# A change to a kernel

A Trainium2 kernel in Tile for eight cores. Each change is traced through the code before it is run; then its result is given, and at the end why.

## The inputs

From the reference program:

~~~python
kernel_name = 'mk_xattn_seq_d2_seqx_r4_4d7997'
~~~

The reference program's inputs, by name, type and shape, before any split over the cores:

~~~text
x: bfloat16 [64, 128, 256]
ctx_1024: bfloat16 [64, 128, 256]
L0_xattn_ln_q_g: bfloat16 [256]
L0_xattn_ln_q_b: bfloat16 [256]
L0_xattn_ln_k_g: bfloat16 [256]
L0_xattn_ln_k_b: bfloat16 [256]
L0_xattn_ln_v_g: bfloat16 [256]
L0_xattn_ln_v_b: bfloat16 [256]
L0_xattn_Wq: bfloat16 [16, 64, 256]
L0_xattn_Wk: bfloat16 [16, 64, 256]
L0_xattn_Wv: bfloat16 [16, 64, 256]
L0_xattn_fc_w: bfloat16 [256, 1024]
L0_xattn_fc_b: bfloat16 [256]
L0_xattn_rel_bias: bfloat16 [1023]
L0_xattn_ln2_g: bfloat16 [256]
L0_xattn_ln2_b: bfloat16 [256]
L0_xattn_W1: bfloat16 [1024, 256]
L0_xattn_b1: bfloat16 [1024]
L0_xattn_W2: bfloat16 [256, 1024]
L0_xattn_b2: bfloat16 [256]
L1_xattn_Wq: bfloat16 [256, 256]
L1_xattn_bq: bfloat16 [256]
L1_xattn_Wk: bfloat16 [256, 16]
L1_xattn_bk: bfloat16 [16]
L1_xattn_Wv: bfloat16 [256, 16]
L1_xattn_bv: bfloat16 [16]
L1_xattn_Wo: bfloat16 [256, 256]
L1_xattn_bo: bfloat16 [256]
L1_xattn_Wg: bfloat16 [512, 256]
L1_xattn_bg: bfloat16 [256]
L1_xattn_rms_w: bfloat16 [256]
~~~

## The kernel

This version passes the check below. Parts that the changes do not touch are left out, as marked.

~~~python
import concourse.bass as bass
from concourse import mybir
from concourse.masks import make_identity
from contextlib import ExitStack
BF = mybir.dt.bfloat16
F32 = mybir.dt.float32
AF = mybir.ActivationFunctionType
OP = mybir.AluOpType
AX = mybir.AxisListType
NB = 8
D = 256
SHIFT0 = 30.0
SHIFT1 = 30.0
RL_LO = 2.0 ** -100
RL_HI = 2.0 ** 70
PREFIX0 = "L0_xattn_"
PREFIX1 = "L1_xattn_"
LAT = 0.18
SAME = 0.10
TABLE_LOAD = 1.28
def input_shard_spec():
    cores = ("core_a", "core_b", "hbm")
    return {"x": (cores, None, None), "ctx_1024": (cores, None, None)}
def dram_ap(t, offset, ap):
    return bass.AP(t, offset, ap)
def bcast_mid(ap, n):
# ... lines 27 to 29 left out
class Buf:
    def __init__(self, pool, shape, dtype, name, tag=None, bufs=1):
        self.args = (pool, shape, dtype, name, tag or name, bufs)
        self.tag, self.bufs = (id(pool), tag or name), bufs
        self.users, self.t = [], None
    def alloc(self):
        pool, shape, dtype, name, tag, bufs = self.args
        self.t = pool.tile(shape, dtype, name=name, tag=tag, bufs=bufs)
    def __getitem__(self, ix):
        return self.t[ix]
class Op:
    __slots__ = ("alts", "prio", "phase", "deps", "nsucc", "bufs", "eng", "end", "order", "table", "slack", "succ", "left")
class Plan:
    def __init__(self):
        self.ops, self.writers, self.phase = [], {}, 0
    def have(self, token, at):
        o = Op()
        o.alts, o.prio, o.phase, o.deps, o.bufs = [], 0, 0, [], []
        o.eng, o.end, o.order, o.table, o.slack = "DMA", at, -1, None, 0
        self.writers.setdefault(token, []).append(o)
    def add(self, alts, r=(), w=(), prio=0.0, table=None, slack=0.0, phase=None):
        o = Op()
        o.alts, o.prio, o.table, o.phase, o.slack = alts, prio, table, phase, slack
        o.deps = []
        for t in r:
            assert t in self.writers, t
            o.deps += [d for d in self.writers[t] if d not in o.deps]
        for t in w:
            self.writers.setdefault(t, []).append(o)
        o.bufs = []
        for t in list(r) + list(w):
            b = t[0] if isinstance(t, tuple) else t
            if isinstance(b, Buf) and b not in o.bufs:
                o.bufs.append(b)
                b.users.append(o)
        o.eng = o.end = o.order = None
        self.ops.append(o)
        return o
    def run(self):
        free, table = {}, [None]
        live = {}
        for o in self.ops:
            o.succ, o.left = [], 0
        for o in self.ops:
            for d in o.deps:
                if d.order is None:
# ... lines 76 to 81 left out
        ready = [o for o in self.ops if o.left == 0]
        n, order = 0, []
        allocated = set()
        while n < len(self.ops):
            cur = min((p for p, c in phases.items() if c), default=None)
            cands = []
            for o in ready:
                if o.phase is not None and o.phase != cur:
                    continue
                at, ok = 0.0, True
                for b in o.bufs:
                    if id(b) in allocated:
                        continue
                    lst = live.get(b.tag, ())
                    if len(lst) >= b.bufs:
                        for u in lst[-b.bufs].users:
                            if u.order is None:
                                ok = False
                                break
                            at = max(at, u.end + LAT)
                    if not ok:
                        break
                if not ok:
# ... lines 105 to 138 left out
            for s in o.succ:
                s.left -= 1
                if s.left == 0:
                    ready.append(s)
            order.append((o, best[4]))
            n += 1
        for o, alt in order:
            for b in o.bufs:
                if b.t is None:
                    b.alloc()
            alt[2]()
        return max(o.end for o in self.ops)
def forward(tc, ins, out, ok_out, safe):
    nc = tc.nc
    I0 = {k[len(PREFIX0):]: v for k, v in ins.items() if k.startswith(PREFIX0)}
    I1 = {k[len(PREFIX1):]: v for k, v in ins.items() if k.startswith(PREFIX1)}
    V, S, G, PE = nc.vector, nc.scalar, nc.gpsimd, nc.tensor
    with (
# ... lines 157 to 162 left out
    ):
        P = Plan()
        def mm():
            return Buf(pp, [128, 512], F32, "mm", "mm", 4)
        def mmb():
            return Buf(pp, [128, 1024], BF, "mmb", "mm", 4)
        def sc():
            return Buf(pp, [128, 2, 4, 128], F32, "sc", "sc", 2)
        def cbuf(shape, name, dtype=BF, tag=None):
            return Buf(cp, shape, dtype, name, tag)
        def wbuf(shape, name, dtype=BF, tag=None):
            return Buf(wp, shape, dtype, name, tag)
        def rbuf(shape, name, dtype=BF, bufs=3):
            return Buf(rp, shape, dtype, name, None, bufs)
        ident = cp.tile([128, 128], BF, name="ident")
        make_identity(nc, ident[:])
        nhalf = cp.tile([128, 8], F32, name="nhalf")
        G.memset(nhalf[:], -0.5)
        P.have("ident", 0.5)
        def ld(eng, shape, src, name, at, tag=None):
            b = Buf(cp, shape, BF, name, tag)
            b.alloc()
            eng.dma_start(out=b.t[:], in_=src)
            P.have(b, at)
            return b
        xs = cp.tile([128, NB, D], BF, name="xs")
        cs = cp.tile([128, NB, D], BF, name="cs")
        ctx_r = ins["ctx_1024"].rearrange("b t d -> t b d")
        x_r = ins["x"].rearrange("b t d -> t b d")
        vec_at = {}
        def load_vecs(eng, specs, name, at):
            n = sum(k for _, _, k in specs)
            rows = Buf(cp, [n, 128], BF, name + "_r")
            rows.alloc()
            cols = cbuf([128, n], name, F32)
            r = 0
            for vn, src, k in specs:
                eng.dma_start(out=rows.t[r:r + k, :], in_=src.rearrange("(k p) -> k p", p=128))
                vec_at[vn] = (cols, r)
                r += k
            P.have(rows, at)
            return rows, cols, n
        def vec(name, k):
            cols, r = vec_at[name]
            return cols.t[:, r + k:r + k + 1]
        def nat(src2d, name, tag, at):
            if not safe:
                b = Buf(cp, [128, 2, 1024], BF, name + "T", "T" + name)
                b.alloc()
                for k in range(2):
                    nc.sync.dma_start_transpose(out=b.t[:, k, :], in_=src2d[:, k * 128:(k + 1) * 128])
                    P.have((b, k), at)
                return b
            return ld(nc.sync, [128, 8, D], src2d.rearrange("(j p) d -> p j d", p=128), name, at, tag)
        def nat2(src2d, name, tag, at):
            if not safe:
                b = Buf(cp, [128, 8, D], BF, name + "T", "T" + name)
                b.alloc()
                for k in range(8):
                    nc.sync.dma_start_transpose(out=b.t[:, k, :], in_=src2d[:, k * 128:(k + 1) * 128])
                for h in range(2):
                    P.have((b, h), at)
                return b
            return ld(nc.sync, [128, 2, 1024], src2d.rearrange("(j p) d -> p j d", p=128), name, at, tag)
        def row(src, name, at, n=D):
            return ld(nc.sync, [128, n], dram_ap(src, 0, [[0, 128], [1, n]]), name, at)
        vecA = load_vecs(nc.scalar, (
            ("qg", I0["ln_q_g"], 2), ("qb", I0["ln_q_b"], 2), ("kg", I0["ln_k_g"], 2),
            ("vg", I0["ln_v_g"], 2), ("vb", I0["ln_v_b"], 2)), "vecA", 6.5)
        nc.sync.dma_start(out=xs[:, 0:4], in_=x_r[:, 0:4])
        P.have(("xs", 0), 2.6)
        wq_n = nat(I0["Wq"].rearrange("h e d -> (h e) d"), "wq_n", "N0", 4.3)
        nc.sync.dma_start(out=cs[:, 0:4], in_=ctx_r[:, 0:4])
        P.have(("cs", 0), 5.0)
        wk_n = nat(I0["Wk"].rearrange("h e d -> (h e) d"), "wk_n", "N1", 6.7)
        brel = ld(nc.scalar, [128, 128], dram_ap(I0["rel_bias"], 384, [[1, 128], [1, 128]]), "brel", 8.0)
        wv_n = nat(I0["Wv"].rearrange("h e d -> (h e) d"), "wv_n", "N2", 8.5)
        nc.sync.dma_start(out=xs[:, 4:8], in_=x_r[:, 4:8])
        P.have(("xs", 1), 9.4)
        nc.sync.dma_start(out=cs[:, 4:8], in_=ctx_r[:, 4:8])
        P.have(("cs", 1), 10.2)
        fc_n = nat2(I0["fc_w"], "fc_n", "N3", 11.9)
        w1_n = nat(I0["W1"], "w1_n", "N4", 13.5)
        w2_n = nat2(I0["W2"], "w2_n", "N5", 15.0)
        fcb_r = row(I0["fc_b"], "fcb_r", 15.2)
        b2_r = row(I0["b2"], "b2_r", 15.4)
        vecB = load_vecs(nc.sync, (
            ("hg", I0["ln2_g"], 2), ("hb", I0["ln2_b"], 2), ("b1", I0["b1"], 8),
            ("bq", I1["bq"], 2), ("bo", I1["bo"], 2)), "vecB", 19.0)
        L = {}
        for nm, key, k, n in (("wq1", "Wq", 2, D), ("wk1", "Wk", 2, 16), ("wv1", "Wv", 2, 16),
                              ("wo1", "Wo", 2, D), ("wg1", "Wg", 4, D)):
            L[nm] = ld(nc.sync, [128, k, n], I1[key].rearrange("(k p) e -> p k e", p=128), nm, 21.0)
        wq1, wk1, wv1, wo1, wg1 = (L[k] for k in ("wq1", "wk1", "wv1", "wo1", "wg1"))
        bg_row = ld(nc.sync, [1, D], dram_ap(I1["bg"], 0, [[D, 1], [1, D]]), "bg_row", 22.0)
        bo_r = row(I1["bo"], "bo_r", 23.0)
        rms_r = row(I1["rms_w"], "rms_r", 23.0)
        bv_r = row(I1["bv"], "bv_r", 23.0, 16)
        def pe(cost, fn, r, w, prio):
            P.add([("P", cost, fn)], r, w, prio)
        def dve(cost, fn, r, w, prio):
            P.add([("V", cost, fn)], r, w, prio)
        def pool(cost, fn, r, w, prio):
            P.add([("G", cost, fn)], r, w, prio)
        def act(cost, fn, r, w, prio, table=None, phase=None):
            P.add([("S", cost, fn)], r, w, prio, table, phase=phase)
        def evac(n, bf, o, i, r, w, prio, pen_s=0.0):
            P.add([("V", 0.07 + n * (0.00052 if bf else 0.00104), lambda: V.tensor_copy(o(), i())),
                   ("S", 0.07 + n * 0.00083, lambda: S.copy(o(), i()), pen_s)], r, w, prio)
        def affine(o, i, sc_, b_, r, w, prio, n=512):
# ... lines 273 to 282 left out
        def rstd(var, n, eps, name, r, w, prio):
            def fn():
                ve = rp.tile([128, n], F32, name=name + "_ve")
                G.tensor_scalar(out=ve[:], in0=var(), scalar1=eps, scalar2=None, op0=OP.add)
                G.tensor_tensor(out=w.t[:], in0=ve[:], in1=nhalf[:, 0:n], op=OP.pow)
# ... lines 288 to 300 left out
        for b in range(NB):
            pool(0.08, lambda b=b: G.memset(vh[b].t[:, :, 64:65], 1.0), [], [(vh[b], 1)], -8)
        cent, mask1 = cbuf([128, 128], "cent", F32), cbuf([128, 128], "mask1")
        ones_row, v1 = cbuf([1, 128], "ones_row"), wbuf([128, NB, 17], "v1")
        bo_h, wo_h = cbuf([128, D], "bo_h"), cbuf([128, 2, D], "wo_h")
        wk_eo = [cbuf([128, 2, 128], "wkE"), cbuf([128, 2, 128], "wkO")]
        neg1 = cbuf([128, 128], "neg1", F32)
        CL = 30
        def mk_cent():
# ... lines 310 to 321 left out
        for w_, o_ in zip(wk_eo, (0, 16)):
            pool(0.3, lambda w_=w_: G.memset(w_.t[:], 0.0), [], [(w_, 0)], CL)
            for k in range(2):
                pool(0.2, lambda w_=w_, o_=o_, k=k: G.tensor_copy(
                    w_.t[:, k, :].rearrange("p (g c) -> p g c", c=32)[:, :, o_:o_ + 16],
                    bcast_mid(wk1.t[:, k, :], 4)), [wk1, (w_, 0)], [w_], CL)
        pool(0.85, lambda: G.tensor_scalar(out=bo_h.t[:], in0=bo_r.t[:], scalar1=0.5, scalar2=None, op0=OP.mult),
             [bo_r], [bo_h], CL)
        pool(1.5, lambda: G.tensor_scalar(out=wo_h.t[:], in0=wo1.t[:], scalar1=0.5, scalar2=None, op0=OP.mult),
             [wo1], [wo_h], CL)
        if safe:
            pool(0.5, lambda: G.tensor_scalar(out=neg1.t[:], in0=mask1.t[:], scalar1=-1.0, scalar2=4e9,
                                              op0=OP.add, op1=OP.mult), [mask1], [neg1], CL)
        def transpose_nat(n_, name, prio):
            if not safe:
                return n_
            wt = cbuf([128, 2, 1024], name, tag="T" + n_.args[3])
            for k in range(2):
                ps = mmb()
                def fn(k=k, ps=ps):
                    for j in range(8):
                        PE.transpose(ps.t[:, j * 128:(j + 1) * 128], n_.t[:, j, k * 128:(k + 1) * 128], ident[:])
                pe(0.53, fn, ["ident", n_], [ps], prio)
                evac(1024, True, lambda k=k: wt.t[:, k, :], lambda ps=ps: ps.t[:], [ps], [(wt, k)], prio)
            return wt
        def transpose_nat2(n_, name, prio):
            if not safe:
                return n_
            wt = cbuf([128, 8, D], name, tag="T" + n_.args[3])
            for h in range(2):
                ps = mmb()
                def fn(h=h, ps=ps):
                    for kk in range(4):
                        for j in range(2):
                            k = h * 4 + kk
                            PE.transpose(ps.t[:, kk * 256 + j * 128: kk * 256 + (j + 1) * 128],
                                         n_.t[:, j, k * 128:(k + 1) * 128], ident[:])
# ... lines 359 to 361 left out
            return wt
        def both(b):
            return [(b, 0), (b, 1)]
        def A(b, off=0.0):
            return b + off
        PW = {"wq": -4, "wk": -3, "wv": -1, "fc": 0.8, "w1": 6.0, "w2": 6.5, "gate": 7.0}
        wqT = transpose_nat(wq_n, "wqT", PW["wq"])
        load_cols(vecA, -3.5)
        wkT = transpose_nat(wk_n, "wkT", PW["wk"])
        wvT = transpose_nat(wv_n, "wvT", PW["wv"])
        fcT = transpose_nat2(fc_n, "fcT", PW["fc"])
        w1T = transpose_nat(w1_n, "w1T", PW["w1"])
# ... lines 374 to 387 left out
        qnT, knT, vnT, cT, qT, kT, kE, kO, hT, x2T, q1T, ff = ({} for _ in range(12))
        def LNP(g):
            return -6 if g == 0 else 0.2
        for g in range(2):
            base = LNP(g)
            norm = {}
            for which, src in (("x", xs), ("c", cs)):
# ... lines 395 to 397 left out
                for i in range(4):
                    def st_fn(i=i, mv=mv, src=src, g=g):
                        st = rp.tile([128, 6], F32, name="st", bufs=4)
# ... lines 401 to 405 left out
                for i in range(4):
# ... lines 407 to 411 left out
                    P.add([("V", 0.26, ap(V)), ("G", 0.85, ap(G), 0.3)], [mv, rs, (which + "s", g)], [nb], wb + 0.1)
            def tr_tok(tiles, k, deps, prio):
                ps = mmb()
                def fn():
                    for i, t in enumerate(tiles()):
                        PE.transpose(ps.t[:, i * 128:(i + 1) * 128], t[:, k * 128:(k + 1) * 128], ident[:])
# ... lines 418 to 440 left out
                        def fn(ps=ps, wT=wT, srcT=srcT, g=g, m=m):
                            for k in range(2):
                                PE.matmul(ps.t[:], lhsT=wT.t[:, k, m * 128:(m + 1) * 128], rhs=srcT[g].t[:, k, :],
                                          start=(k == 0), stop=(k == 1))
# ... lines 445 to 451 left out
                    def fn(ps=ps, g=g, j=j, half=half):
                        for k in range(2):
                            PE.matmul(ps.t[:], lhsT=vnT[g].t[:, k, j * 128:(j + 1) * 128],
                                      rhs=wvT.t[:, k, half * 512:(half + 1) * 512], start=(k == 0), stop=(k == 1))
# ... lines 456 to 459 left out
        for g in range(2):
# ... lines 461 to 464 left out
                def fn(ps=ps, g=g, k=k):
                    for i in range(4):
                        PE.transpose(ps.t[:, i * 128:(i + 1) * 128], cs[:, 4 * g + i, k * 128:(k + 1) * 128], ident[:])
# ... lines 468 to 472 left out
                def fn(ps=ps, g=g, w_=w_):
                    for k in range(2):
                        PE.matmul(ps.t[:], lhsT=w_.t[:, k, :], rhs=cT[g].t[:, k, :], start=(k == 0), stop=(k == 1))
# ... lines 476 to 478 left out
            def fn(ps=ps, g=g):
                for j in range(4):
                    for k in range(2):
                        PE.matmul(ps.t[:, j * 16:(j + 1) * 16], lhsT=cT[g].t[:, k, j * 128:(j + 1) * 128],
                                  rhs=wv1.t[:, k, :], start=(k == 0), stop=(k == 1))
            pe(0.45, fn, both(cT[g]) + [wv1], [ps], pr)
            dve(0.14, lambda ps=ps, g=g: V.tensor_tensor(
                out=v1.t[:, 4 * g:4 * g + 4, 0:16], in0=ps.t[:, 0:64].rearrange("p (b e) -> p b e", e=16),
                in1=bcast_mid(bv_r.t[:], 4), op=OP.add), [ps, bv_r], [(v1, g)], pr)
        rl0 = wbuf([128, NB, 16], "rl0", F32)
        rl1 = wbuf([128, NB, 16], "rl1", F32)
        PB = 2 if safe else 3
        def safe_probs(ps, pt, half, bias, mul, deps, scale, prio):
            raw = rbuf([128, 8, 128], "raw", F32, 1)
            mx = rbuf([128, 8], "mx", F32, 1)
            pexp = rbuf([128, 8, 128], "pexp", BF, 1)
            tp = mmb()
            def fn():
                p8 = ps.t[:].rearrange("t a p s -> t (a p) s")
                if mul is not None:
                    V.tensor_tensor(out=raw.t[:], in0=p8, in1=bcast_mid(mul.t[:], 8), op=OP.mult)
                    p8 = raw.t[:]
                V.tensor_tensor(out=raw.t[:], in0=p8, in1=bcast_mid(bias.t[:], 8), op=OP.add)
                V.tensor_reduce(out=mx.t[:], in_=raw.t[:], op=OP.max, axis=AX.X)
                V.tensor_tensor(out=raw.t[:], in0=raw.t[:], in1=bcast_last(mx.t[:], 128), op=OP.subtract)
            dve(4.0, fn, [ps] + deps, [raw, mx], prio)
            act(1.0, lambda: S.activation(out=pexp.t[:], in_=raw.t[:], func=AF.Exp, scale=scale), [raw], [pexp], prio,
                "exp", 0 if bias is not neg1 else 2)
            def tr():
                for i in range(8):
                    PE.transpose(tp.t[:, i * 128:(i + 1) * 128], pexp.t[:, i, :], ident[:])
            pe(0.53, tr, [pexp, "ident"], [tp], prio)
            dve(0.6, lambda: V.tensor_copy(pt.t[:, half].rearrange("s a p t -> s (a p) t"),
                                           tp.t[:].rearrange("s (i t) -> s i t", t=128)), [tp], [(pt, half)], prio)
        def fast_probs(ps, pt, half, mul, scale, shift, prio, phase):
            def flat():
                return pt.t[:, half].rearrange("s a p t -> s (a p) t")
            act(0.905, lambda: S.activation(out=flat(), in_=ps.t[:].rearrange("s a p t -> s (a p) t"), func=AF.Exp,
                                            bias=-shift, scale=scale), [ps], [(pt, half)], prio, "exp", phase)
            def mul_on(E):
                return lambda: E.tensor_tensor(out=flat(), in0=flat(), in1=bcast_mid(mul.t[:], 8), op=OP.mult)
            P.add([("V", 0.60, mul_on(V)), ("G", 2.2, mul_on(G), 0.5)], [(pt, half), mul], [(pt, half)], prio + 0.05)
        hn = [wbuf([128, D], f"hn{b}") for b in range(NB)]
        x1b = [wbuf([128, D], f"x1b{b}", F32) for b in range(NB)]
        x2 = [wbuf([128, D], f"x2{b}") for b in range(NB)]
        GROUPS = ((0, 6), (6, 11), (11, 16))
        def attention0(b):
# ... lines 526 to 528 left out
            for half in range(2):
                ps = sc()
                pr = A(b, 0.5 * half)
                def fn(ps=ps, half=half):
                    for p in range(4):
                        for par in range(2):
                            rows = slice(par * 64, par * 64 + 64)
                            lt, rt = (qT, kT) if safe else (kT, qT)
                            PE.matmul(ps.t[:, par, p, :], lhsT=lt[g].t[rows, half * 4 + p, tok],
                                      rhs=rt[g].t[rows, half * 4 + p, tok], start=True, stop=True,
                                      tile_position=(par * 64, 0))
                ms = range(4 * half, 4 * half + 4)
                pe(0.45, fn, [(qT[g], m) for m in ms] + [(kT[g], m) for m in ms], [ps], pr - 0.4)
                if safe:
                    safe_probs(ps, pt, half, bias_ts, None, [bias_ts], 0.125, pr)
                else:
                    fast_probs(ps, pt, half, expB, 0.125, SHIFT0, pr - 0.1, 0)
            at = rbuf([128, 16, 64], "at", bufs=2)
            for gi, (h0, h1) in enumerate(GROUPS):
                po = mm()
                n = h1 - h0
                def fn(po=po, h0=h0, h1=h1):
                    for h in range(h0, h1):
                        pair, par = divmod(h, 2)
                        half, p = divmod(pair, 4)
                        PE.matmul(po.t[:, (h - h0) * 65:(h - h0 + 1) * 65], lhsT=pt.t[:, half, par, p, :],
                                  rhs=vh[b].t[:, h, :], start=True, stop=True)
# ... lines 556 to 567 left out
            def fn():
                for k in range(8):
                    PE.transpose(ps.t[:, k * 128:(k + 1) * 128],
                                 at.t[:, 2 * k:2 * k + 2, :].rearrange("t h e -> t (h e)"), ident[:])
# ... lines 572 to 585 left out
            def stats():
                st = rp.tile([128, 6], F32, name="st", bufs=4)
# ... lines 588 to 593 left out
            def norm_on(E):
                return lambda: E.tensor_scalar(out=hn[b].t[:], in0=x1.t[:], scalar1=mv.t[:, 0:1], scalar2=rs.t[:, 0:1],
                                               op0=OP.subtract, op1=OP.mult)
            P.add([("V", 0.33, norm_on(V)), ("G", 0.85, norm_on(G), 0.3)], [x1, mv, rs], [hn[b]], pr + 0.1)
        def ffn(g):
            pr = 9.5 + 1.5 * g
            hT[g] = wbuf([128, 2, 512], f"hT{g}", tag=f"qh{g}")
            ff[g] = wbuf([128, 8, 512], f"ff{g}", tag=f"qff{g}")
            x2T[g] = wbuf([128, 2, 512], f"x2T{g}", tag=f"kx{g}")
            q1T[g] = wbuf([128, 2, 512], f"q1T{g}", tag=f"vq{g}")
            bs = range(4 * g, 4 * g + 4)
            for k in range(2):
                ps = mmb()
                def fn(ps=ps, k=k):
                    for i, b in enumerate(bs):
                        PE.transpose(ps.t[:, i * 128:(i + 1) * 128], hn[b].t[:, k * 128:(k + 1) * 128], ident[:])
                pe(0.27, fn, [hn[b] for b in bs] + ["ident"], [ps], pr)
                affine(lambda k=k: hT[g].t[:, k, :], lambda ps=ps: ps.t[:, 0:512], ("hg", k), ("hb", k),
                       [ps, vecB[1]], [(hT[g], k)], pr)
            for m in range(8):
                ps = mm()
                def fn(ps=ps, m=m):
                    for k in range(2):
                        PE.matmul(ps.t[:], lhsT=w1T.t[:, k, m * 128:(m + 1) * 128], rhs=hT[g].t[:, k, :],
                                  start=(k == 0), stop=(k == 1))
                pe(0.53, fn, both(w1T) + both(hT[g]), [ps], pr + 0.1)
                act(0.59, lambda ps=ps, m=m: S.activation(out=ff[g].t[:, m, :], in_=ps.t[:], func=AF.Gelu,
                                                          bias=vec("b1", m)),
                    [ps, vecB[1]], [(ff[g], m)], pr + 0.1, "gelu", 1)
            for j, b in enumerate(bs):
                ps = mm()
                def fn(ps=ps, j=j):
                    for k in range(8):
                        PE.matmul(ps.t[:, 0:256], lhsT=ff[g].t[:, k, j * 128:(j + 1) * 128], rhs=w2T.t[:, k, :],
                                  start=(k == 0), stop=(k == 7))
                pe(1.05, fn, [(ff[g], m) for m in range(8)] + both(w2T), [ps], pr + 0.3)
                dve(0.34, lambda ps=ps, b=b: V.tensor_tensor(out=x2[b].t[:], in0=ps.t[:, 0:256], in1=x1b[b].t[:],
                                                             op=OP.add), [ps, x1b[b]], [x2[b]], pr + 0.3)
            for k in range(2):
                ps = mmb()
                def fn(ps=ps, k=k):
                    for i, b in enumerate(bs):
                        PE.transpose(ps.t[:, i * 128:(i + 1) * 128], x2[b].t[:, k * 128:(k + 1) * 128], ident[:])
                pe(0.27, fn, [x2[b] for b in bs] + ["ident"], [ps], pr + 0.4)
                evac(512, True, lambda k=k: x2T[g].t[:, k, :], lambda ps=ps: ps.t[:, 0:512], [ps], [(x2T[g], k)], pr + 0.4)
            for m in range(2):
                ps = mm()
                def fn(ps=ps, m=m):
                    for k in range(2):
                        PE.matmul(ps.t[:], lhsT=wq1.t[:, k, m * 128:(m + 1) * 128], rhs=x2T[g].t[:, k, :],
                                  start=(k == 0), stop=(k == 1))
                pe(0.53, fn, [wq1] + both(x2T[g]), [ps], pr + 0.5)
                P.add([("S", 0.59, lambda ps=ps, m=m: S.activation(out=q1T[g].t[:, m, :], in_=ps.t[:],
                                                                   func=AF.Identity, bias=vec("bq", m))),
                       ("V", 0.66, lambda ps=ps, m=m: V.tensor_scalar(
                           out=q1T[g].t[:, m, :], in0=ps.t[:], scalar1=vec("bq", m), scalar2=None, op0=OP.add))],
                      [ps, vecB[1]], [(q1T[g], m)], pr + 0.5)
        wga, gbias, woT = cbuf([128, 2, D], "wga"), cbuf([1, D], "gbias"), cbuf([128, 2, D], "woT")
        def gate_weights(pr):
            ps = mmb()
            def fn(ps=ps):
                for m in range(2):
                    for i in range(2):
                        PE.transpose(ps.t[:, m * 256 + i * 128:m * 256 + (i + 1) * 128],
                                     wo1.t[:, i, m * 128:(m + 1) * 128], ident[:])
            pe(0.27, fn, [wo1, "ident"], [ps], pr)
            evac(512, True, lambda: woT.t[:].rearrange("p m i -> p (m i)"), lambda ps=ps: ps.t[:, 0:512], [ps], [woT], pr)
            bo_c = cbuf([128, 2], "bo_c")
            for m in range(2):
                dve(0.1, lambda m=m: V.tensor_copy(bo_c.t[:, m:m + 1], vec("bo", m)), [vecB[1]], [bo_c], pr)
            pb = mm()
            def fb():
                for m in range(2):
                    PE.matmul(pb.t[0:1, 0:256], lhsT=bo_c.t[:, m:m + 1], rhs=wg1.t[:, m, :], start=(m == 0), stop=(m == 1))
            pe(0.3, fb, [bo_c, wg1], [pb], pr)
            dve(0.34, lambda: V.tensor_tensor(out=gbias.t[:], in0=pb.t[0:1, 0:256], in1=bg_row.t[:], op=OP.add),
                [pb, bg_row], [gbias], pr)
            for i in range(2):
                ps = mm()
                def fn(ps=ps, i=i):
                    for m in range(2):
                        PE.matmul(ps.t[:, 0:256], lhsT=woT.t[:, m, i * 128:(i + 1) * 128], rhs=wg1.t[:, m, :],
                                  start=(m == 0), stop=(m == 1))
                pe(0.27, fn, [woT, wg1], [ps], pr)
                evac(256, False, lambda i=i: wga.t[:, i, :], lambda ps=ps: ps.t[:, 0:256], [ps], [(wga, i)], pr)
        every, cc_box = [], []
        def layer1(b):
            g, j = divmod(b, 4)
            tok = slice(j * 128, (j + 1) * 128)
            base = 12.0 + 0.5 * b
            pt = Buf(rp, [128, 2, 2, 4, 128], BF, "pt", "pt", PB)
            for half in range(2):
                ps = sc()
                def fn(ps=ps, half=half):
                    for par, kk in ((0, kE), (1, kO)):
                        for gi in range(2):
                            gr = half * 2 + gi
                            rows = slice(gr * 32, gr * 32 + 32)
                            if safe:
                                for mt in range(2):
                                    PE.matmul(ps.t[:, gi, 2 * par + mt, :], lhsT=q1T[g].t[rows, mt, tok],
                                              rhs=kk[g].t[rows, tok], start=True, stop=True, tile_position=(gr * 32, 0))
                            else:
                                PE.matmul(ps.t[:, gi, 2 * par:2 * par + 2, :], lhsT=kk[g].t[rows, tok],
                                          rhs=q1T[g].t[rows, :, tok], start=True, stop=True, tile_position=(gr * 32, 0))
                pe(0.52, fn, both(q1T[g]) + [kE[g], kO[g]], [ps], base + 0.1 * half)
                if safe:
                    safe_probs(ps, pt, half, neg1, mask1, [neg1, mask1], 0.25, base + 0.1 * half)
                else:
                    fast_probs(ps, pt, half, mask1, 0.25, SHIFT1, base + 0.1 * half, 2)
            po = mm()
            def pvf():
                for h in range(16):
                    mt, rem = divmod(h, 8)
                    gr, par = divmod(rem, 2)
                    half, gi = divmod(gr, 2)
# ... lines 710 to 724 left out
            pe(0.15, tr, [a1, "ident"], [ps], base)
            a1T = rbuf([128, 2, 128], "a1T", bufs=2)
            evac(256, True, lambda: a1T.t[:].rearrange("p k t -> p (k t)"), lambda: ps.t[:, 0:256], [ps], [a1T], base)
            xm = rbuf([128, D], "xm")
            def mk_xm():
                G.tensor_scalar(out=xm.t[:], in0=x2[b].t[:], scalar1=-0.5, scalar2=None, op0=OP.mult)
                G.tensor_tensor(out=xm.t[:], in0=xm.t[:], in1=bo_h.t[:], op=OP.add)
            pool(1.5, mk_xm, [x2[b], bo_h], [xm], base + 0.5)
            pg = mm()
            def gate():
                for k in range(2):
                    PE.matmul(pg.t[:, 256:512], lhsT=x2T[g].t[:, k, tok], rhs=wg1.t[:, 2 + k, :],
                              start=(k == 0), stop=False)
                PE.matmul(pg.t[:, 256:512], lhsT=ones_row.t[:], rhs=gbias.t[:], start=False, stop=False)
                for k in range(2):
                    PE.matmul(pg.t[:, 256:512], lhsT=a1T.t[:, k, :], rhs=wga.t[:, k, :], start=False, stop=(k == 1))
                for k in range(2):
                    PE.matmul(pg.t[:, 0:256], lhsT=a1T.t[:, k, :], rhs=wo_h.t[:, k, :], start=(k == 0), stop=(k == 1))
            pe(1.1, gate, both(x2T[g]) + [wg1, gbias, ones_row, a1T, wo_h] + both(wga), [pg], base)
            th, t1, u, o = rbuf([128, D], "th", bufs=2), rbuf([128, D], "t1", bufs=2), rbuf([128, D], "u", bufs=2), rbuf([128, D], "o")
            act(0.27, lambda: S.activation(out=th.t[:], in_=pg.t[:, 256:512], func=AF.Tanh, scale=0.5),
                [pg], [th], base, "exp", 2)
            dve(0.34, lambda: V.tensor_tensor(out=t1.t[:], in0=pg.t[:, 0:256], in1=xm.t[:], op=OP.add), [pg, xm], [t1], base)
            dve(0.34, lambda: V.scalar_tensor_tensor(out=u.t[:], in0=th.t[:], scalar=1.0, in1=pg.t[:, 256:512],
                                                     op0=OP.add, op1=OP.mult), [th, pg], [u], base)
            dve(0.20, lambda: V.tensor_tensor(out=o.t[:], in0=u.t[:], in1=t1.t[:], op=OP.mult), [u, t1], [(o, 0)], base)
            dve(0.20, lambda: V.tensor_tensor(out=o.t[:], in0=o.t[:], in1=x2[b].t[:], op=OP.add),
                [(o, 0), x2[b]], [o], base)
            ss, rs = rbuf([128, 1], "ss", F32), rbuf([128, 1], "rsr", F32)
            def sqf():
                sq = rp.tile([128, D], BF, name="sq", bufs=2)
# ... lines 756 to 759 left out
            P.add([("V", 0.2, lambda: V.tensor_scalar(out=cr.t[:], in0=cent.t[:], scalar1=rs.t[:, 0:1], scalar2=None,
                                                      op0=OP.mult)),
                   ("S", 0.3, lambda: S.activation(out=cr.t[:], in_=cent.t[:], func=AF.Copy, scale=rs.t[:, 0:1]))],
                  [cent, rs], [cr], base)
# ... lines 764 to 777 left out
        def in_range(src, lo, hi, i, r, prio):
            def fn():
                ge = rp.tile([128, 128], BF, name="ge", bufs=1)
                V.tensor_scalar(out=ge[:], in0=src(), scalar1=lo, scalar2=None, op0=OP.is_ge)
                V.scalar_tensor_tensor(out=okt.t[:, i, :], in0=src(), scalar=hi, in1=ge[:], op0=OP.is_le, op1=OP.mult)
# ... lines 783 to 807 left out
        for b in range(NB):
            attention0(b)
        gate_weights(PW["gate"])
        for g in range(2):
            ffn(g)
        dead = [wqT, wkT, wvT, fcT] + ([wq_n, wk_n, wv_n, fc_n] if safe else [])
        evb = [Buf(cp, [128, 8, D], BF, f"every{b}", dead[b].args[4] if b < len(dead) else None) for b in range(NB)]
        def open_cc():
            every.extend(e.t for e in evb)
# ... lines 817 to 822 left out
        for b in range(NB):
            layer1(b)
        if not safe:
            flag()
        P.run()
def kernel(tc, ins, outs):
    nc = tc.nc
    with tc.sbuf_pool(name="flag", bufs=1) as fp:
        ok = fp.tile([1, 1], mybir.dt.int32, name="ok")
# ... lines 832 to 836 left out
~~~

## The check

Each version is built for the chip and then run in the instruction-level simulator with its race detector on. The run must end, and the outputs must be finite and agree with the reference within bounds. A version can fail by a data race, a semaphore race, a deadlock, NaN or inf, wrong values, a read of memory that it has not written, or a refusal by the build. The simulator fills memory that was never written with NaN and refuses most reads of bytes that still belong to an earlier tile. Tile gives a tile its slot at its first write; tiles of one tag take their slots in the order in which the code first writes them, while other ready work may be reordered; a deadlock over slots is found when the kernel is built. The race detector takes semaphore waits and drains, with what follows from them, as order. Queue order serves between TensorE's matmuls and transposes, except in the row-tile case below; on another engine it does not order a compute instruction's write after an earlier compute instruction's read, whatever the distance. It also counts as data races, when nothing orders them, two engines on one PSUM bank and 32-partition quadrant, reads included; two matmuls from different row tiles of one tiling mode into one bank and quadrant; and two Pool instructions in which different Q7 cores both read or both write the same 16 partitions, the cores being counted from each operand's start partition. A wait on an engine's compute instruction covers its earlier compute instructions. Most reads of SBUF or PSUM bytes last written under another tensor's name are refused, padding included.

## Change 1, to the kernel above

~~~diff
--- before.py
+++ after.py
@@ -15,6 +15,11 @@
 RL_HI = 2.0 ** 70
 PREFIX0 = "L0_xattn_"
 PREFIX1 = "L1_xattn_"
+X_LAST = 7
+F_PRIO = (9.5, 11.0)
+L1_PRIO = 12.0
+L1_STEP = 0.5
+Y_FIRST = 0
 LAT = 0.18
 SAME = 0.10
 TABLE_LOAD = 1.28
@@ -38,7 +43,7 @@
     def __getitem__(self, ix):
         return self.t[ix]
 class Op:
-    __slots__ = ("alts", "prio", "phase", "deps", "nsucc", "bufs", "eng", "end", "order", "table", "slack", "succ", "left")
+    __slots__ = ("alts", "prio", "phase", "deps", "nsucc", "bufs", "eng", "end", "order", "table", "slack", "succ", "left", "gate")
 class Plan:
     def __init__(self):
         self.ops, self.writers, self.phase = [], {}, 0
@@ -47,8 +52,9 @@
         o.alts, o.prio, o.phase, o.deps, o.bufs = [], 0, 0, [], []
         o.eng, o.end, o.order, o.table, o.slack = "DMA", at, -1, None, 0
         self.writers.setdefault(token, []).append(o)
-    def add(self, alts, r=(), w=(), prio=0.0, table=None, slack=0.0, phase=None):
+    def add(self, alts, r=(), w=(), prio=0.0, table=None, slack=0.0, phase=None, gate=None):
         o = Op()
+        o.gate = gate
         o.alts, o.prio, o.table, o.phase, o.slack = alts, prio, table, phase, slack
         o.deps = []
         for t in r:
@@ -65,7 +71,7 @@
         o.eng = o.end = o.order = None
         self.ops.append(o)
         return o
-    def run(self):
+    def schedule(self):
         free, table = {}, [None]
         live = {}
         for o in self.ops:
@@ -85,16 +91,21 @@
         while n < len(self.ops):
             cur = min((p for p, c in phases.items() if c), default=None)
             cands = []
+            waiting = min((o.phase for o in self.ops if o.order is None and o.phase is not None and o.left), default=99)
             for o in ready:
+                if o.gate is not None and o.gate > waiting:
+                    continue
                 if o.phase is not None and o.phase != cur:
                     continue
-                at, ok = 0.0, True
+                at, ok, new = 0.0, True, {}
                 for b in o.bufs:
                     if id(b) in allocated:
                         continue
                     lst = live.get(b.tag, ())
-                    if len(lst) >= b.bufs:
-                        for u in lst[-b.bufs].users:
+                    ahead = new.get(b.tag, 0)
+                    new[b.tag] = ahead + 1
+                    if len(lst) + ahead >= b.bufs:
+                        for u in lst[ahead - b.bufs].users:
                             if u.order is None:
                                 ok = False
                                 break
@@ -142,12 +153,14 @@
                     ready.append(s)
             order.append((o, best[4]))
             n += 1
-        for o, alt in order:
+        self.order = order
+        return max(o.end for o in self.ops)
+    def emit(self):
+        for o, alt in self.order:
             for b in o.bufs:
                 if b.t is None:
                     b.alloc()
             alt[2]()
-        return max(o.end for o in self.ops)
 def forward(tc, ins, out, ok_out, safe):
     nc = tc.nc
     I0 = {k[len(PREFIX0):]: v for k, v in ins.items() if k.startswith(PREFIX0)}
@@ -215,51 +228,50 @@
                 return b
             return ld(nc.sync, [128, 8, D], src2d.rearrange("(j p) d -> p j d", p=128), name, at, tag)
         def nat2(src2d, name, tag, at):
-            if not safe:
-                b = Buf(cp, [128, 8, D], BF, name + "T", "T" + name)
-                b.alloc()
-                for k in range(8):
-                    nc.sync.dma_start_transpose(out=b.t[:, k, :], in_=src2d[:, k * 128:(k + 1) * 128])
-                for h in range(2):
-                    P.have((b, h), at)
-                return b
             return ld(nc.sync, [128, 2, 1024], src2d.rearrange("(j p) d -> p j d", p=128), name, at, tag)
         def row(src, name, at, n=D):
             return ld(nc.sync, [128, n], dram_ap(src, 0, [[0, 128], [1, n]]), name, at)
+        nc.sync.dma_start(out=xs[:, 0:4], in_=x_r[:, 0:4])
+        P.have(("xs", 0), 2.6)
         vecA = load_vecs(nc.scalar, (
             ("qg", I0["ln_q_g"], 2), ("qb", I0["ln_q_b"], 2), ("kg", I0["ln_k_g"], 2),
-            ("vg", I0["ln_v_g"], 2), ("vb", I0["ln_v_b"], 2)), "vecA", 6.5)
-        nc.sync.dma_start(out=xs[:, 0:4], in_=x_r[:, 0:4])
-        P.have(("xs", 0), 2.6)
-        wq_n = nat(I0["Wq"].rearrange("h e d -> (h e) d"), "wq_n", "N0", 4.3)
+            ("vg", I0["ln_v_g"], 2), ("vb", I0["ln_v_b"], 2)), "vecA", 7.0)
+        wq_n = nat(I0["Wq"].rearrange("h e d -> (h e) d"), "wq_n", "N0", 6.0)
         nc.sync.dma_start(out=cs[:, 0:4], in_=ctx_r[:, 0:4])
-        P.have(("cs", 0), 5.0)
-        wk_n = nat(I0["Wk"].rearrange("h e d -> (h e) d"), "wk_n", "N1", 6.7)
+        P.have(("cs", 0), 6.8)
         brel = ld(nc.scalar, [128, 128], dram_ap(I0["rel_bias"], 384, [[1, 128], [1, 128]]), "brel", 8.0)
-        wv_n = nat(I0["Wv"].rearrange("h e d -> (h e) d"), "wv_n", "N2", 8.5)
+        wk_n = nat(I0["Wk"].rearrange("h e d -> (h e) d"), "wk_n", "N1", 9.2)
+        wv_n = nat(I0["Wv"].rearrange("h e d -> (h e) d"), "wv_n", "N2", 11.5)
         nc.sync.dma_start(out=xs[:, 4:8], in_=x_r[:, 4:8])
-        P.have(("xs", 1), 9.4)
+        P.have(("xs", 1), 12.3)
         nc.sync.dma_start(out=cs[:, 4:8], in_=ctx_r[:, 4:8])
-        P.have(("cs", 1), 10.2)
-        fc_n = nat2(I0["fc_w"], "fc_n", "N3", 11.9)
-        w1_n = nat(I0["W1"], "w1_n", "N4", 13.5)
-        w2_n = nat2(I0["W2"], "w2_n", "N5", 15.0)
-        fcb_r = row(I0["fc_b"], "fcb_r", 15.2)
-        b2_r = row(I0["b2"], "b2_r", 15.4)
+        P.have(("cs", 1), 13.1)
+        fcb_r = row(I0["fc_b"], "fcb_r", 14.0)
+        fc_n = nat2(I0["fc_w"], "fc_n", "N3", 15.5)
+        b2_r = row(I0["b2"], "b2_r", 16.0)
+        L = {}
+        def ld1(nm, key, k, n, at):
+            L[nm] = ld(nc.sync, [128, k, n], I1[key].rearrange("(k p) e -> p k e", p=128), nm, at)
+        ld1("wk1", "Wk", 2, 16, 17.0)
+        ld1("wv1", "Wv", 2, 16, 17.0)
+        bv_r = row(I1["bv"], "bv_r", 18.0, 16)
         vecB = load_vecs(nc.sync, (
             ("hg", I0["ln2_g"], 2), ("hb", I0["ln2_b"], 2), ("b1", I0["b1"], 8),
-            ("bq", I1["bq"], 2), ("bo", I1["bo"], 2)), "vecB", 19.0)
-        L = {}
-        for nm, key, k, n in (("wq1", "Wq", 2, D), ("wk1", "Wk", 2, 16), ("wv1", "Wv", 2, 16),
-                              ("wo1", "Wo", 2, D), ("wg1", "Wg", 4, D)):
-            L[nm] = ld(nc.sync, [128, k, n], I1[key].rearrange("(k p) e -> p k e", p=128), nm, 21.0)
+            ("bq", I1["bq"], 2), ("bo", I1["bo"], 2)), "vecB", 20.0)
+        w1_n = nat(I0["W1"], "w1_n", "N4", 23.0)
+        w2_n = nat2(I0["W2"], "w2_n", "N5", 24.5)
+        ld1("wq1", "Wq", 2, D, 26.0)
+        ld1("wo1", "Wo", 2, D, 27.0)
+        ld1("wg1", "Wg", 4, D, 28.0)
         wq1, wk1, wv1, wo1, wg1 = (L[k] for k in ("wq1", "wk1", "wv1", "wo1", "wg1"))
-        bg_row = ld(nc.sync, [1, D], dram_ap(I1["bg"], 0, [[D, 1], [1, D]]), "bg_row", 22.0)
-        bo_r = row(I1["bo"], "bo_r", 23.0)
-        rms_r = row(I1["rms_w"], "rms_r", 23.0)
-        bv_r = row(I1["bv"], "bv_r", 23.0, 16)
-        def pe(cost, fn, r, w, prio):
-            P.add([("P", cost, fn)], r, w, prio)
+        bg_row = cbuf([1, 2, D], "bg_row")
+        bg_row.alloc()
+        for i, key in enumerate(("bg", "bo")):
+            nc.sync.dma_start(out=bg_row.t[:, i, :], in_=dram_ap(I1[key], 0, [[D, 1], [1, D]]))
+        P.have(bg_row, 29.0)
+        rms_r = row(I1["rms_w"], "rms_r", 30.0)
+        def pe(cost, fn, r, w, prio, gate=None):
+            P.add([("P", cost, fn)], r, w, prio, gate=gate)
         def dve(cost, fn, r, w, prio):
             P.add([("V", cost, fn)], r, w, prio)
         def pool(cost, fn, r, w, prio):
@@ -302,7 +314,7 @@
             pool(0.08, lambda b=b: G.memset(vh[b].t[:, :, 64:65], 1.0), [], [(vh[b], 1)], -8)
         cent, mask1 = cbuf([128, 128], "cent", F32), cbuf([128, 128], "mask1")
         ones_row, v1 = cbuf([1, 128], "ones_row"), wbuf([128, NB, 17], "v1")
-        bo_h, wo_h = cbuf([128, D], "bo_h"), cbuf([128, 2, D], "wo_h")
+        wo_h = cbuf([128, 2, D], "wo_h")
         wk_eo = [cbuf([128, 2, 128], "wkE"), cbuf([128, 2, 128], "wkO")]
         neg1 = cbuf([128, 128], "neg1", F32)
         CL = 30
@@ -325,8 +337,6 @@
                 pool(0.2, lambda w_=w_, o_=o_, k=k: G.tensor_copy(
                     w_.t[:, k, :].rearrange("p (g c) -> p g c", c=32)[:, :, o_:o_ + 16],
                     bcast_mid(wk1.t[:, k, :], 4)), [wk1, (w_, 0)], [w_], CL)
-        pool(0.85, lambda: G.tensor_scalar(out=bo_h.t[:], in0=bo_r.t[:], scalar1=0.5, scalar2=None, op0=OP.mult),
-             [bo_r], [bo_h], CL)
         pool(1.5, lambda: G.tensor_scalar(out=wo_h.t[:], in0=wo1.t[:], scalar1=0.5, scalar2=None, op0=OP.mult),
              [wo1], [wo_h], CL)
         if safe:
@@ -345,8 +355,6 @@
                 evac(1024, True, lambda k=k: wt.t[:, k, :], lambda ps=ps: ps.t[:], [ps], [(wt, k)], prio)
             return wt
         def transpose_nat2(n_, name, prio):
-            if not safe:
-                return n_
             wt = cbuf([128, 8, D], name, tag="T" + n_.args[3])
             for h in range(2):
                 ps = mmb()
@@ -488,7 +496,11 @@
         rl0 = wbuf([128, NB, 16], "rl0", F32)
         rl1 = wbuf([128, NB, 16], "rl1", F32)
         PB = 2 if safe else 3
-        def safe_probs(ps, pt, half, bias, mul, deps, scale, prio):
+        def ph0(b):
+            return 0 if b <= X_LAST else 2
+        def ph1(b):
+            return 2 if b < Y_FIRST else 4
+        def safe_probs(ps, pt, half, bias, mul, deps, scale, prio, phase):
             raw = rbuf([128, 8, 128], "raw", F32, 1)
             mx = rbuf([128, 8], "mx", F32, 1)
             pexp = rbuf([128, 8, 128], "pexp", BF, 1)
@@ -503,7 +515,7 @@
                 V.tensor_tensor(out=raw.t[:], in0=raw.t[:], in1=bcast_last(mx.t[:], 128), op=OP.subtract)
             dve(4.0, fn, [ps] + deps, [raw, mx], prio)
             act(1.0, lambda: S.activation(out=pexp.t[:], in_=raw.t[:], func=AF.Exp, scale=scale), [raw], [pexp], prio,
-                "exp", 0 if bias is not neg1 else 2)
+                "exp", phase)
             def tr():
                 for i in range(8):
                     PE.transpose(tp.t[:, i * 128:(i + 1) * 128], pexp.t[:, i, :], ident[:])
@@ -538,11 +550,11 @@
                                       rhs=rt[g].t[rows, half * 4 + p, tok], start=True, stop=True,
                                       tile_position=(par * 64, 0))
                 ms = range(4 * half, 4 * half + 4)
-                pe(0.45, fn, [(qT[g], m) for m in ms] + [(kT[g], m) for m in ms], [ps], pr - 0.4)
+                pe(0.45, fn, [(qT[g], m) for m in ms] + [(kT[g], m) for m in ms], [ps], pr - 0.4, ph0(b))
                 if safe:
-                    safe_probs(ps, pt, half, bias_ts, None, [bias_ts], 0.125, pr)
+                    safe_probs(ps, pt, half, bias_ts, None, [bias_ts], 0.125, pr, ph0(b))
                 else:
-                    fast_probs(ps, pt, half, expB, 0.125, SHIFT0, pr - 0.1, 0)
+                    fast_probs(ps, pt, half, expB, 0.125, SHIFT0, pr - 0.1, ph0(b))
             at = rbuf([128, 16, 64], "at", bufs=2)
             for gi, (h0, h1) in enumerate(GROUPS):
                 po = mm()
@@ -596,7 +608,7 @@
                                                op0=OP.subtract, op1=OP.mult)
             P.add([("V", 0.33, norm_on(V)), ("G", 0.85, norm_on(G), 0.3)], [x1, mv, rs], [hn[b]], pr + 0.1)
         def ffn(g):
-            pr = 9.5 + 1.5 * g
+            pr = F_PRIO[g]
             hT[g] = wbuf([128, 2, 512], f"hT{g}", tag=f"qh{g}")
             ff[g] = wbuf([128, 8, 512], f"ff{g}", tag=f"qff{g}")
             x2T[g] = wbuf([128, 2, 512], f"x2T{g}", tag=f"kx{g}")
@@ -616,10 +628,10 @@
                     for k in range(2):
                         PE.matmul(ps.t[:], lhsT=w1T.t[:, k, m * 128:(m + 1) * 128], rhs=hT[g].t[:, k, :],
                                   start=(k == 0), stop=(k == 1))
-                pe(0.53, fn, both(w1T) + both(hT[g]), [ps], pr + 0.1)
+                pe(0.53, fn, both(w1T) + both(hT[g]), [ps], pr + 0.1, 1 + 2 * g)
                 act(0.59, lambda ps=ps, m=m: S.activation(out=ff[g].t[:, m, :], in_=ps.t[:], func=AF.Gelu,
                                                           bias=vec("b1", m)),
-                    [ps, vecB[1]], [(ff[g], m)], pr + 0.1, "gelu", 1)
+                    [ps, vecB[1]], [(ff[g], m)], pr + 0.1, "gelu", 1 + 2 * g)
             for j, b in enumerate(bs):
                 ps = mm()
                 def fn(ps=ps, j=j):
@@ -648,7 +660,7 @@
                        ("V", 0.66, lambda ps=ps, m=m: V.tensor_scalar(
                            out=q1T[g].t[:, m, :], in0=ps.t[:], scalar1=vec("bq", m), scalar2=None, op0=OP.add))],
                       [ps, vecB[1]], [(q1T[g], m)], pr + 0.5)
-        wga, gbias, woT = cbuf([128, 2, D], "wga"), cbuf([1, D], "gbias"), cbuf([128, 2, D], "woT")
+        wga, gbias, woT = cbuf([128, 2, D], "wga"), cbuf([1, 2, D], "gbias"), cbuf([128, 2, D], "woT")
         def gate_weights(pr):
             ps = mmb()
             def fn(ps=ps):
@@ -666,8 +678,10 @@
                 for m in range(2):
                     PE.matmul(pb.t[0:1, 0:256], lhsT=bo_c.t[:, m:m + 1], rhs=wg1.t[:, m, :], start=(m == 0), stop=(m == 1))
             pe(0.3, fb, [bo_c, wg1], [pb], pr)
-            dve(0.34, lambda: V.tensor_tensor(out=gbias.t[:], in0=pb.t[0:1, 0:256], in1=bg_row.t[:], op=OP.add),
-                [pb, bg_row], [gbias], pr)
+            dve(0.34, lambda: V.tensor_tensor(out=gbias.t[:, 1, :], in0=pb.t[0:1, 0:256], in1=bg_row.t[:, 0, :], op=OP.add),
+                [pb, bg_row], [(gbias, 1)], pr)
+            pool(0.85, lambda: G.tensor_scalar(out=gbias.t[:, 0, :], in0=bg_row.t[:, 1, :], scalar1=0.5, scalar2=None,
+                                               op0=OP.mult), [bg_row], [(gbias, 0)], pr)
             for i in range(2):
                 ps = mm()
                 def fn(ps=ps, i=i):
@@ -680,27 +694,27 @@
         def layer1(b):
             g, j = divmod(b, 4)
             tok = slice(j * 128, (j + 1) * 128)
-            base = 12.0 + 0.5 * b
+            base = L1_PRIO + L1_STEP * b
             pt = Buf(rp, [128, 2, 2, 4, 128], BF, "pt", "pt", PB)
-            for half in range(2):
-                ps = sc()
-                def fn(ps=ps, half=half):
-                    for par, kk in ((0, kE), (1, kO)):
-                        for gi in range(2):
-                            gr = half * 2 + gi
+            pss = [sc(), sc()]
+            def scf():
+                for par, kk in ((0, kE), (1, kO)):
+                    for mt in range(2 if safe else 1):
+                        for gr in range(4):
+                            ps, gi = pss[gr // 2], gr % 2
                             rows = slice(gr * 32, gr * 32 + 32)
                             if safe:
-                                for mt in range(2):
-                                    PE.matmul(ps.t[:, gi, 2 * par + mt, :], lhsT=q1T[g].t[rows, mt, tok],
-                                              rhs=kk[g].t[rows, tok], start=True, stop=True, tile_position=(gr * 32, 0))
+                                PE.matmul(ps.t[:, gi, 2 * par + mt, :], lhsT=q1T[g].t[rows, mt, tok],
+                                          rhs=kk[g].t[rows, tok], start=True, stop=True, tile_position=(gr * 32, 0))
                             else:
                                 PE.matmul(ps.t[:, gi, 2 * par:2 * par + 2, :], lhsT=kk[g].t[rows, tok],
                                           rhs=q1T[g].t[rows, :, tok], start=True, stop=True, tile_position=(gr * 32, 0))
-                pe(0.52, fn, both(q1T[g]) + [kE[g], kO[g]], [ps], base + 0.1 * half)
+            pe(0.5, scf, both(q1T[g]) + [kE[g], kO[g]], pss, base, ph1(b))
+            for half in range(2):
                 if safe:
-                    safe_probs(ps, pt, half, neg1, mask1, [neg1, mask1], 0.25, base + 0.1 * half)
+                    safe_probs(pss[half], pt, half, neg1, mask1, [neg1, mask1], 0.25, base + 0.1 * half, ph1(b))
                 else:
-                    fast_probs(ps, pt, half, mask1, 0.25, SHIFT1, base + 0.1 * half, 2)
+                    fast_probs(pss[half], pt, half, mask1, 0.25, SHIFT1, base + 0.1 * half, ph1(b))
             po = mm()
             def pvf():
                 for h in range(16):
@@ -725,26 +739,23 @@
             pe(0.15, tr, [a1, "ident"], [ps], base)
             a1T = rbuf([128, 2, 128], "a1T", bufs=2)
             evac(256, True, lambda: a1T.t[:].rearrange("p k t -> p (k t)"), lambda: ps.t[:, 0:256], [ps], [a1T], base)
-            xm = rbuf([128, D], "xm")
-            def mk_xm():
-                G.tensor_scalar(out=xm.t[:], in0=x2[b].t[:], scalar1=-0.5, scalar2=None, op0=OP.mult)
-                G.tensor_tensor(out=xm.t[:], in0=xm.t[:], in1=bo_h.t[:], op=OP.add)
-            pool(1.5, mk_xm, [x2[b], bo_h], [xm], base + 0.5)
             pg = mm()
             def gate():
+                PE.matmul(pg.t[:], lhsT=ones_row.t[:], rhs=gbias.t[:].rearrange("p k d -> p (k d)"),
+                          start=True, stop=False)
                 for k in range(2):
                     PE.matmul(pg.t[:, 256:512], lhsT=x2T[g].t[:, k, tok], rhs=wg1.t[:, 2 + k, :],
-                              start=(k == 0), stop=False)
-                PE.matmul(pg.t[:, 256:512], lhsT=ones_row.t[:], rhs=gbias.t[:], start=False, stop=False)
+                              start=False, stop=False)
                 for k in range(2):
-                    PE.matmul(pg.t[:, 256:512], lhsT=a1T.t[:, k, :], rhs=wga.t[:, k, :], start=False, stop=(k == 1))
+                    PE.matmul(pg.t[:, 256:512], lhsT=a1T.t[:, k, :], rhs=wga.t[:, k, :], start=False, stop=False)
                 for k in range(2):
-                    PE.matmul(pg.t[:, 0:256], lhsT=a1T.t[:, k, :], rhs=wo_h.t[:, k, :], start=(k == 0), stop=(k == 1))
-            pe(1.1, gate, both(x2T[g]) + [wg1, gbias, ones_row, a1T, wo_h] + both(wga), [pg], base)
+                    PE.matmul(pg.t[:, 0:256], lhsT=a1T.t[:, k, :], rhs=wo_h.t[:, k, :], start=False, stop=(k == 1))
+            pe(1.1, gate, both(x2T[g]) + [wg1, ones_row, a1T, wo_h] + both(gbias) + both(wga), [pg], base)
             th, t1, u, o = rbuf([128, D], "th", bufs=2), rbuf([128, D], "t1", bufs=2), rbuf([128, D], "u", bufs=2), rbuf([128, D], "o")
             act(0.27, lambda: S.activation(out=th.t[:], in_=pg.t[:, 256:512], func=AF.Tanh, scale=0.5),
-                [pg], [th], base, "exp", 2)
-            dve(0.34, lambda: V.tensor_tensor(out=t1.t[:], in0=pg.t[:, 0:256], in1=xm.t[:], op=OP.add), [pg, xm], [t1], base)
+                [pg], [th], base, "exp", ph1(b))
+            dve(0.34, lambda: V.scalar_tensor_tensor(out=t1.t[:], in0=x2[b].t[:], scalar=-0.5, in1=pg.t[:, 0:256],
+                                                     op0=OP.mult, op1=OP.add), [pg, x2[b]], [t1], base)
             dve(0.34, lambda: V.scalar_tensor_tensor(out=u.t[:], in0=th.t[:], scalar=1.0, in1=pg.t[:, 256:512],
                                                      op0=OP.add, op1=OP.mult), [th, pg], [u], base)
             dve(0.20, lambda: V.tensor_tensor(out=o.t[:], in0=u.t[:], in1=t1.t[:], op=OP.mult), [u, t1], [(o, 0)], base)
@@ -810,7 +821,7 @@
         gate_weights(PW["gate"])
         for g in range(2):
             ffn(g)
-        dead = [wqT, wkT, wvT, fcT] + ([wq_n, wk_n, wv_n, fc_n] if safe else [])
+        dead = [wqT, wkT, wvT, fcT, fc_n] + ([wq_n, wk_n, wv_n] if safe else [])
         evb = [Buf(cp, [128, 8, D], BF, f"every{b}", dead[b].args[4] if b < len(dead) else None) for b in range(NB)]
         def open_cc():
             every.extend(e.t for e in evb)
@@ -824,7 +835,8 @@
             layer1(b)
         if not safe:
             flag()
-        P.run()
+        P.schedule()
+        P.emit()
 def kernel(tc, ins, outs):
     nc = tc.nc
     with tc.sbuf_pool(name="flag", bufs=1) as fp:
~~~

### Trace

1. The diff, in order.
- Constants: `X_LAST`, `F_PRIO`, `L1_PRIO`, `L1_STEP`, `Y_FIRST`. `Op` and `Plan.add` gain `gate`.
- `run` splits into `schedule` and `emit`. The planner gains `waiting`, the gate test, and a per-op count `new` of unallocated buffers per tag.
- `nat2` and `transpose_nat2` lose the fast branch, so fc and W2 load naturally (tags N3, N5) and go through PE and the `mm` tag.
- Loads are reordered with new modelled times. `bo_r` goes; `bg_row` becomes [1,2,256].
- `bo_h` and `xm` go; `gbias` becomes [1,2,256], with a Pool half and a Vector half.
- Phases become 0, 1, 3, 4 through `ph0`, `1 + 2 * g`, `ph1`.
- Layer 1 scores become one op over two `sc` tiles.
- The gate matmul begins with one 512-column bias matmul; `t1` becomes a scalar_tensor_tensor.
- `dead` gains `fc_n`.

2. Planner slot count. `lst[ahead - b.bufs].users`: for `scf`, bufs=2. The first tile has ahead=0 and looks at lst[-2]; the second has ahead=1 and looks at lst[-1]. With lst of length 1, the first passes and the second sees 1+1>=2 and checks lst[-1], the only live tile. With an empty list neither is tested. Would ahead equal bufs, giving lst[0]? That needs more new buffers of a tag in one op than its slots. `raw`/`mx` have different tags, `evb` has eight distinct ones, and `scf` has two against two slots. Closed for the printed ops.

3. Phases by hand. `ph0(0)`, `ph0(3)`, `ph0(7)` all give 0 since b<=7. `ph1(0)` and `ph1(7)` give 4 since b<0 is false. Gelu gives 1 for g=0 and 3 for g=1. Dependencies run 0 → 1 and 3 → 4, never back from a later phase. Parts of `layer1`, `mk_mask` and `run` are left out, so any phase there is not judged.

4. Can a gate block itself? `waiting` is the least phase among unscheduled ops with `left` above zero. Attention scores have gate 0 and 0>waiting never holds. ffn(0) has gate 1, which opens once every phase-0 exp has its inputs; those need only gate-0 or ungated work. ffn(1) has gate 3 and needs the gate-1 matmuls done. Layer 1 has gate 4, and tanh waiting in phase 4 gives waiting=4, and 4>4 is false. No cycle among the gates.

5. Slot cycle through `mm`? An ffn matmul holds an `mm` slot until Gelu, and Gelu waits for phase 0. The gate admits the W1 matmuls only when all phase-0 exps are dependency-ready, which narrows the window compared with no gate. A remaining safe-path exp also wants the single `pexp` slot, hence an earlier transposition into `mm`; its priority (about 7.5) is ahead of ffn's 9.6. Selection lines are left out, so only this possibility remains, not a shown cycle.

6. Emission. `emit` walks `self.order`, allocates in o.bufs order, and calls `alt[2]()`. The waited users of an older tile all have an order before the new owner, so the code order of each tag matches the plan. The split loses nothing: `P.schedule()` then `P.emit()`. The dropped return value of `run` was not used.

7. fc and W2 in the fast path. `ld(nc.sync, [128, 2, 1024], ...)` fills tag N3; `fcT` is [128,8,256] under "Tfc_n", as `n_.args[3]` is the name. Half h=0 writes kk 0..3 into 4×256 bf16 columns = 2048 bytes, exactly one `mm` bank; h=1 does k=4..7. Source columns k*128 stop at 1024. The evacuation at 359-361 is left out. The transposition output is BF, as its input. Every pair of elements is contiguous.

8. `dead` in the fast path has five entries: every4 takes tag N3, 2×1024×2 = 4096 bytes against 8×256×2 = 4096. In the safe path there are eight, b=0..7, so all alias. Does every4 overwrite fc_n while PE reads it? `fc_n` is in the transposition's `r`, so it is in that op's bufs and users; a same-tag slot passes only after those users, and Tile releases on all accessors. `open_cc` is left out in part. Fast space grows by two 4 KiB tiles less one; the safe path already carries N0 to N5 as well.

9. Loads. The five L entries are all made before `(L[k] for k in ...)`; `bv_r` is made earlier. `bg_row.t[:, i, :]` takes i=0 bg and i=1 bo, each [1,256], filling all 512 elements. `P.have(bg_row, 29.0)` precedes its readers.

10. gbias. Vector writes `gbias.t[:, 1, :]` with token (gbias,1), Pool writes half 0 with (gbias,0). The reader lists `both(gbias)`. Both writers touch partition 0 on disjoint bytes; Pool reads SBUF only. All 512 values are written before PE reads.

11. Layer 1 banks. `sc` is [128,2,4,128] fp32 = 4096 bytes, two banks; index 1 picks the bank. gr=0 → pss[0] bank 0, gr=1 → pss[0] bank 1, gr=2 → pss[1] bank 0, gr=3 → pss[1] bank 1. Do two row tiles meet in one bank? No: each of the four has its own, which satisfies the Trainium skill's PSUM page. par=1 returns to the same row tile and bank at columns 2..3; its start clears bits, not data, and nothing accumulates. Safe writes 2*par+mt = 0,1,2,3, covering all four. PSUM total: 4 + 2×2 = 8 banks.

12. Gate accumulation. The first matmul writes pg[:, 0:512] with start=True: [1,128] by [1,512] gives 512 fp32, one bank, all bits set. Six following matmuls use start=False, so 256:512 receives gbias half 1 + x2 part + a1 part, and 0:256 receives 0.5·bo + wo_h part. Does the missing stop on 256:512 matter? The Trainium skill's PSUM page says last_mm has no observable effect; the final 0:256 matmul does set it. No second start clears the bank.

13. `t1` = -0.5·x2 + pg[0:256]. Formerly pg + (-0.5·x2 + 0.5·bo); the bias now sits in pg, so the values agree up to rounding. in0 is SBUF and in1 PSUM: one PSUM input, as that page requires. x2 and pg are both in the op's reads. tanh and `u` still read 256:512 and are ordered by Tile.

14. Weighing. No certain fault was found. The riskiest new access is the joint row-tiled write, closed by `ps, gi = pss[gr // 2], gr % 2`; second is the shared bias bank, closed by start=True only on the 512-column matmul. What stays open is the planner's slot choice in unseen lines. The forecast is a pass.

Verdict before the run: it passes the check (chance of passing: 82 in 100).

### Result

The version passed the check.

## Why change 1 passed

A near version deadlocked:

~~~text
concourse.bass_interp.DeadlockException: Deadlock detected!
Tile sc_3863 (needed by I-3866, InstMatmult from kernel.py::702) is waiting for a slot of tag 'sc' (without tag= or offset=, a tile's tag is its name) of pool 'ps' (bufs=2); all of that tag's slots are held by sc_3822, sc_3862.
If the tiles on a line above must be live at the same time, raise bufs= for their tag or give some of them another tag.
Core 0, ins I-3867, InstMatmult from kernel.py::702 deadlocked waiting for instruction I-3866, InstMatmult from kernel.py::702 to start in instruction I-3867
[cut]
~~~

From that version to this one:

~~~diff
--- before.py
+++ after.py
@@ -16,6 +16,9 @@
 PREFIX0 = "L0_xattn_"
 PREFIX1 = "L1_xattn_"
-X_LAST = 5
-Y_FIRST = 2
+X_LAST = 7
+F_PRIO = (9.5, 11.0)
+L1_PRIO = 12.0
+L1_STEP = 0.5
+Y_FIRST = 0
 LAT = 0.18
 SAME = 0.10
@@ -95,11 +98,13 @@
                 if o.phase is not None and o.phase != cur:
                     continue
-                at, ok = 0.0, True
+                at, ok, new = 0.0, True, {}
                 for b in o.bufs:
                     if id(b) in allocated:
                         continue
                     lst = live.get(b.tag, ())
-                    if len(lst) >= b.bufs:
-                        for u in lst[-b.bufs].users:
+                    ahead = new.get(b.tag, 0)
+                    new[b.tag] = ahead + 1
+                    if len(lst) + ahead >= b.bufs:
+                        for u in lst[ahead - b.bufs].users:
                             if u.order is None:
                                 ok = False
@@ -604,5 +609,5 @@
             P.add([("V", 0.33, norm_on(V)), ("G", 0.85, norm_on(G), 0.3)], [x1, mv, rs], [hn[b]], pr + 0.1)
         def ffn(g):
-            pr = 9.5 + 1.5 * g
+            pr = F_PRIO[g]
             hT[g] = wbuf([128, 2, 512], f"hT{g}", tag=f"qh{g}")
             ff[g] = wbuf([128, 8, 512], f"ff{g}", tag=f"qff{g}")
@@ -690,5 +695,5 @@
             g, j = divmod(b, 4)
             tok = slice(j * 128, (j + 1) * 128)
-            base = 12.0 + 0.5 * b
+            base = L1_PRIO + L1_STEP * b
             pt = Buf(rp, [128, 2, 2, 4, 128], BF, "pt", "pt", PB)
             pss = [sc(), sc()]
~~~

The easiest place to break was `pss = [sc(), sc()]`: one op now takes both slots of tag 'sc' (bufs 2). The planner should then see that all readers of both older tiles are already planned, since `emit` writes out all of the op's matmuls, which write both tiles, before any op planned later, and a reader left unplanned can need TensorE work that stands behind them.

The passing version counts them. `lst[ahead - b.bufs]` is lst[-2] for the first new tile and lst[-1] for the second, and any user with `u.order is None` blocks the op.

The near version tested `lst[-b.bufs]`, that is lst[-2], for both tiles. The newest tile's reader could still be unplanned; by the line numbers of the diffs kernel.py::702 is the `safe` matmul, so that reader is the Vector op of `safe_probs`, not an exp. Its message fits: sc_3863 waits while sc_3862, likely its own partner, and the older sc_3822 hold both slots. I-3866, from kernel.py::702, needs sc_3863, and I-3867 waits behind it. Which reader of sc_3822 was stuck, and behind what, is not named.

`X_LAST` and `Y_FIRST` changed too: 5 and 2 put attention0(6), attention0(7), layer1(0) and layer1(1) together in phase 2. With 7 and 0 that mixing is gone, but two successive layer-1 pairs would still meet the old test. The new constants with the old count are not run. The priorities are unchanged in value.

The deciding rule, one slot per live tile of a tag, comes from the message; the miscount is in the code.

On a chip. No chip run of this version is shown, and a pass in the simulator leaves that open.

The trace in hindsight. Step 2 decided it: lst[-2] for the first tile and lst[-1] for the second is exactly the count that the near version lacked. Step 6 rightly adds that emission allocates in the planned order. Recounted and correct: 8 PSUM banks, 4096 bytes per `sc` tile, six matmuls with start=False, five fast and eight safe `dead` entries, phases 0, 1, 3, 4. Step 14 ranked the row-tiled banks as riskiest, although the near version broke at the slot count. Steps 3, 5, 7, 8 and 14 touched left-out lines and said so, except that step 5 took the exp's place from priority alone. The pass settles, for the paths built in this check, the `mm` slot doubt of step 5 and the open planner choice of step 14.

To carry over. When one planned op starts to take several tiles of one tag, check that the planner tests a different older tile for each new one, and that every reader of those older tiles is ordered before the op.
